# A change to a kernel

A Trainium2 kernel in Tile for eight cores. Each change is traced through the code before it is run; then its result is given, and at the end why.

## The inputs

From the reference program:

~~~python
kernel_name = 'mk_seq_postln_d1_jaxref_r8_1ed4a5'
~~~

The reference program's inputs, by name, type and shape, before any split over the cores:

~~~text
L0_attn_u: bfloat16 [32, 256, 128]
L0_attn_a_params: bfloat16 [64]
L0_attn_B_w: bfloat16 [128, 128]
L0_attn_C_w: bfloat16 [128, 128]
L0_attn_D: bfloat16 [128]
L0_ffn_router_w: bfloat16 [128, 8]
L0_ffn_router_b: bfloat16 [8]
L0_ffn_sw1: bfloat16 [128, 256]
L0_ffn_sb1: bfloat16 [256]
L0_ffn_sw2: bfloat16 [256, 128]
L0_ffn_sb2: bfloat16 [128]
L0_ffn_rw1: bfloat16 [8, 128, 256]
L0_ffn_rb1: bfloat16 [8, 256]
L0_ffn_rw2: bfloat16 [8, 256, 128]
L0_ffn_rb2: bfloat16 [8, 128]
~~~

## The kernel

This version passes the check below.

~~~python
import math
import ml_dtypes
import numpy as np
from concourse import bass, libnrt, mybir
BF = mybir.dt.bfloat16
F32 = mybir.dt.float32
ALU = mybir.AluOpType
ACTF = mybir.ActivationFunctionType
AX = mybir.AxisListType
ET = mybir.EngineType
NB = 4
S = 256
D = 128
H = 256
E = 8
EPS = 1e-5
ORDER = """
L1_0_0 L1_0_1 EVD2 EVD4 Z1 G_0_0 EV6 UC2 V2 UT3 SQ1 W2 ZT1 L1_0_2 UC3 VAR1 ST2 LG0 V3 G_0_1 MX0 L1_0_3 W3 GT2 G_0_2
L1_0_4 EXS0 G_0_3 EPS1 EO0_0_1 MK0 ST3 TANH0 G_0_4 POW1 L1_0_5 DEN0 Z2 REC0 G_0_5 L1_0_6 EXM0 DG1 ROT8 SQ2 ZS0 MKE0
L1_0_7 ZR0 ZT2 GT3 WT0 EV8 BC1 XW0_0_1 G_0_6 VAR2 L1_0_8 X1 G_0_7 WTT0 EPS2 WTC0 G_0_8 L1_1_0 POW2 Z3 WB0 G_1_0 LG1
L1_1_1 DG2 MX1 SQ3 L1_1_2 L1_1_3 EXS1 ZT3 MK1 ZI0 TANH1 G_1_1 VAR3 BC2 DEN1 EPS3 REC1 G_1_2 POW3 L1_1_8 EXM1 X2
EO0_2_3 G_1_3 MKE1 ZS1 DG3 L1_1_4 G_1_8 ZR1 XW0_2_3 L1_1_5 LG2 G_1_4 L2S0 MX2 L1_1_6 WT1 G_1_5 ADD0_2_3 EXS2 MK2
WTT1 BC3 TANH2 G_1_6 WTC1 DEN2 L1_1_7 WB1 REC2 ZI1 X3 G_1_7 L1_2_0 EXM2 L1_2_1 ZS2 MKE2 G_2_0 L2S1 ZR2 L1_2_2
HP0_6_7 WT2 HD0_4_5 G_2_1 WTT2 L1_2_3 ADD0_0_1 G_2_2 WTC2 L1_2_8 WB2 L2P0_4_5 G_2_3 L1_2_4 G_2_8 L1_2_5 EO2_0_1
G_2_4 G_2_5 L1_2_6 XW2_0_1 L1_2_7 G_2_6 L2P0_6_7 G_2_7 LG3 L1_3_8 BN0 L1_3_0 G_3_8 MX3 L1_3_1 AG0 EXS3 G_3_0 HD1_6_7
HP1_2_3 L1_3_2 G_3_1 L1_3_3 HD1_4_5 L2P1_6_7 TANH3 G_3_2 HD1_0_1 L2P1_4_5 G_3_3 DEN3 EO3_0_1 RS0 REC3 PW0 HD2_6_7
L2P1_2_3 HP2_2_3 EXM3 L2P1_0_1 NB0 ZS3 HD2_4_5 NO0 EO3_2_3 ZR3 BN1 L1_3_4 ZI2 MK3 G_3_4 L2P2_4_5 AG1 MKE3 RS1 WT3
ADD2_0_1 PW1 XW3_0_1 WTT3 L2S2 L2P2_6_7 XW3_2_3 L1_3_5 NO1 L1_3_6 G_3_5 L1_3_7 L2P2_2_3 WTC3 G_3_6 F0 EO3_4_5 G_3_7
BN2 EO3_6 TL AG2 ZI3 XW3_6 L2S3 ADD3_2_3 RS2 XW3_4_5 EO3_7 PW2 ADD3_0_1 XW3_7 ADD3_6 ADD3_4_5 NB2 ADD3_7 NO2 BN3 AG3
F1 RS3 NO3
"""
def input_shard_spec():
    return {"L0_attn_u": (("core_a", "core_b", "hbm"), None, None)}
def _hi_lo(x):
    hi = x.astype(ml_dtypes.bfloat16)
    lo = (x - hi.astype(np.float64)).astype(ml_dtypes.bfloat16)
    return hi, lo
def _constants():
    n = np.arange(128)
    k = np.arange(64)
    f = np.zeros((128, 128))
    f[:64] = np.sqrt(2 / 128) * np.cos(2 * np.pi * np.outer(k, n) / 128)
    f[64:] = -np.sqrt(2 / 128) * np.sin(2 * np.pi * np.outer(k, n) / 128)
    f[0] = np.sqrt(1 / 128)
    f[64] = np.sqrt(1 / 128) * (-1.0) ** n
    jf = np.concatenate([f[64:], -f[:64]], 0)
    ft = np.concatenate([f.T, jf.T], 1)
    sine = np.zeros((128, 128))
    sine[:63] = -2 * np.sin(2 * np.pi * np.outer(np.arange(1, 64), np.arange(128) % 64) / 128)
    shi, slo = _hi_lo(sine)
    ident = np.eye(128).astype(ml_dtypes.bfloat16)
    v = -np.ones(128) / np.sqrt(128)
    v[127] += 1
    refl = np.eye(128) - 2 * np.outer(v, v) / (v @ v)
    q = (np.eye(128) - 1 / 128) @ refl
    q[:, 127] = 0
    hz = refl.copy()
    hz[:, 127] = 0
    hhi, hlo = _hi_lo(hz)
    first = np.concatenate([shi, slo], 1)[:64]
    second = np.concatenate([*_hi_lo(ft), ident, *_hi_lo(q)], 1)
    third = np.concatenate([hhi, hlo, hz.T.astype(ml_dtypes.bfloat16)], 1)
    return [np.ascontiguousarray(a) for a in (first, second, third)]
def kernel(tc, ins, outs):
    nc = tc.nc
    consts = [nc.inline_tensor(a, name=f"const{i}") for i, a in enumerate(_constants())]
    with (
        tc.sbuf_pool(name="keep", bufs=1) as keep,
        tc.sbuf_pool(name="work", bufs=4) as work,
        tc.sbuf_pool(name="hid", bufs=19) as hid,
        tc.psum_pool(name="ph", bufs=3) as psh,
        tc.psum_pool(name="pz", bufs=2) as psz,
        tc.psum_pool(name="pm", bufs=3) as psm,
    ):
        widths = [2, 1, 1]
        every = [keep.tile([128, 8, 256 * w], BF, name=f"every{c}") for c, w in enumerate(widths)]
        mine = [keep.tile([128, w, 2, 128], BF, name=f"mine{c}") for c, w in enumerate(widths)]
        with tc.collective(
            replica_groups=[list(range(8))],
            shared_outs=[t[:] for t in every],
            sems=3,
        ) as cc:
            if True:
                _body(tc, nc, ins, consts, keep, work, hid, psh, psz, psm, every, mine, cc, outs[0])
def _body(tc, nc, ins, consts, keep, work, hid, psh, psz, psm, every, mine, cc, out):
    g = lambda k: ins[k]
    mm = nc.tensor.matmul
    def gm(o, lhsT, rhs, start, stop=True):
        mm(o, lhsT=lhsT, rhs=rhs, start=start, stop=stop, skip_group_check=True)
    def pm(shape, dt=F32):
        return psm.tile(shape, dt, tag="m", name="m")
    def ph_(shape, dt=F32):
        return psh.tile(shape, dt, tag="h", name="h")
    def pz(shape, dt=F32):
        return psz.tile(shape, dt, tag="z", name="z")
    def sb(shape, dt, name):
        return keep.tile(shape, dt, name=name)
    with tc.manual_schedule():
        tt = sb([128, S], F32, "tt")
        nc.gpsimd.iota(tt[:], pattern=[[1, S]], base=0, channel_multiplier=0, allow_small_or_imprecise_dtypes=True)
        cw_sb = sb([128, 128], BF, "cw_sb")
        nc.gpsimd.dma_start(out=cw_sb[:], in_=g("L0_attn_C_w")[:, :])
        c1 = sb([64, 256], BF, "c1")
        nc.sync.dma_start(out=c1[:], in_=consts[0][:, :])
        a_sb = sb([64, 1], BF, "a_sb")
        nc.sync.dma_start(out=a_sb[:], in_=g("L0_attn_a_params").rearrange("(p o) -> p o", o=1))
        b_sb = sb([128, 128], BF, "b_sb")
        nc.sync.dma_start(out=b_sb[:], in_=g("L0_attn_B_w")[:, :])
        c2 = sb([128, 896], BF, "c2")
        nc.sync.dma_start(out=c2[:, 0:640], in_=consts[1][:, 0:640])
        u = g("L0_attn_u")
        u_sb = [sb([128, 2, 2, 128], BF, f"u{c}") for c in range(2)]
        def load_u(c, eng=nc.sync):
            eng.dma_start(
                out=u_sb[c][:],
                in_=u[2 * c : 2 * c + 2].rearrange("b (p j) d -> p b (j d)", j=2),
            )
        load_u(0)
        nc.sync.dma_start(out=c2[:, 640:896], in_=consts[1][:, 640:896])
        d_sb = sb([128, 1], BF, "d_sb")
        nc.gpsimd.dma_start(out=d_sb[:], in_=g("L0_attn_D").rearrange("(p o) -> p o", o=1))
        load_u(1)
        c3 = sb([128, 384], BF, "c3")
        nc.sync.dma_start(out=c3[:], in_=consts[2][:, :])
        wraw = sb([128, 9, H], BF, "wraw")
        rwraw = sb([128, E], BF, "rwraw")
        w1t = sb([128, 9, H], BF, "w1t")
        rwt = sb([128, 2, E], BF, "rwt")
        warm = sb([128, 1], F32, "warm")
        nc.vector.memset(warm[:], 0.0)
        idle = sb([128, 512], BF, "idle")
        nc.vector.memset(idle[:], 0.0)
        half = sb([128, 4], F32, "half")
        nc.vector.memset(half[:, 0:2], 0.5)
        nc.vector.memset(half[:, 2:4], -0.5)
        epsv = sb([128, 1], F32, "epsv")
        nc.vector.memset(epsv[:], EPS)
        one = sb([128, 1], F32, "one")
        nc.vector.memset(one[:], 1.0)
        hpi = sb([128, 1], F32, "hpi")
        nc.vector.memset(hpi[:], math.pi / 2)
        ones = sb([128, 128], BF, "ones")
        nc.vector.memset(ones[:], 1.0 / 128)
        onesf = sb([128, 128], BF, "onesf")
        nc.vector.memset(onesf[:], 1.0)
        nc.vector.memset(rwt[:], 0.0)
        rmat = sb([128, 128], BF, "rmat")
        nc.vector.memset(rmat[:], 0.0)
        nc.scalar.activation(warm[:], warm[:], ACTF.Sin)
        nc.vector.tensor_scalar(tt[:], tt[:], -2.0 / math.pi, None, op0=ALU.mult)
        nc.sync.dma_start(out=wraw[:, 0:4], in_=g("L0_ffn_rw1")[0:4].rearrange("e d h -> d e h"))
        nc.sync.dma_start(out=wraw[:, 4:8], in_=g("L0_ffn_rw1")[4:8].rearrange("e d h -> d e h"))
        nc.sync.dma_start(out=wraw[:, 8], in_=g("L0_ffn_sw1")[:, :])
        nc.sync.dma_start(out=rwraw[:], in_=g("L0_ffn_router_w")[:, :])
        nc.sync.dma_start(out=w1t[127:128, 0:8], in_=g("L0_ffn_rb1").rearrange("(o e) h -> o e h", o=1))
        nc.sync.dma_start(out=w1t[127:128, 8], in_=g("L0_ffn_sb1").rearrange("(o h) -> o h", o=1))
        nc.sync.dma_start(out=rwt[127:128, 0], in_=g("L0_ffn_router_b").rearrange("(o h) -> o h", o=1))
        w2 = sb([128, 9, 2, 128], BF, "w2")
        nc.sync.dma_start(out=w2[:, 8], in_=g("L0_ffn_sw2").rearrange("(p j) d -> p j d", j=2))
        for h in range(2):
            es = slice(4 * h, 4 * h + 4)
            nc.sync.dma_start(out=w2[:, es], in_=g("L0_ffn_rw2")[es].rearrange("e (p j) d -> p e j d", j=2))
        nc.sync.dma_start(out=rmat[0:8, :], in_=g("L0_ffn_rb2")[:, :])
        nc.sync.dma_start(out=rmat[8:9, :], in_=g("L0_ffn_sb2").rearrange("(o h) -> o h", o=1))
        x1T = [sb([128, 2, 128], BF, f"x1T{b}") for b in range(NB)]
        wt = [sb([128, 2, 128], BF, f"wt{b}") for b in range(NB)]
        hhi, hlo, hr = (c3[:, 128 * i : 128 * i + 128] for i in range(3))
        fhi, flo = c2[:, 0:256], c2[:, 256:512]
        ident, qhi, qlo = (c2[:, 128 * i : 128 * i + 128] for i in range(4, 7))
        spin_ps = psz.tile([128, 512], F32, tag="z", name="z")
        def spin(n, w=512):
            for _ in range(n):
                gm(spin_ps[:, :w], idle[:, 0:128], idle[:, :w], True)
        uT = [sb([128, S], BF, f"uT{b}") for b in range(NB)]
        uT_ps = {}
        def load_uT(b, copy=True, pool=pm):
            t_ps = pool([128, 2, 128], BF)
            for j in range(2):
                nc.tensor.transpose(t_ps[:, j], u_sb[b // 2][:, b % 2, j], ident)
            uT_ps[b] = t_ps
            if copy:
                copy_uT(b)
        def copy_uT(b, eng=nc.scalar.copy):
            eng(uT[b][:].rearrange("d (p j) -> d j p", j=2), uT_ps[b][:])
        spin(5)
        om_ps = pm([128, 1])
        gm(om_ps[:], c1[:, 0:128], a_sb[:], True, False)
        gm(om_ps[:], c1[:, 128:256], a_sb[:], False)
        q, sg, at = (sb([128, 1], F32, n) for n in ("q", "sg", "at"))
        nc.vector.tensor_scalar(sg[:], om_ps[:], 0.0, 0.5, op0=ALU.is_ge, op1=ALU.subtract)
        nc.vector.tensor_scalar(q[:], om_ps[:], sg[:], 0.5, op0=ALU.mult, op1=ALU.add)
        nc.vector.reciprocal(q[:], q[:])
        spin(2)
        nc.scalar.activation(at[:], q[:], ACTF.Arctan, scale=-1.0, bias=one[:])
        nc.vector.tensor_scalar(at[:], at[:], math.pi / 4, sg[:], op0=ALU.add, op1=ALU.mult)
        fb_ps = pm([128, 256])
        gm(fb_ps[:], b_sb[:], fhi, True, False)
        gm(fb_ps[:], b_sb[:], flo, False)
        load_uT(0, False)
        load_uT(1, False, ph_)
        ct_ps = pm([128, 128])
        gm(ct_ps[:], cw_sb[:], qhi, True, False)
        gm(ct_ps[:], cw_sb[:], qlo, False)
        spin(1)
        fb = sb([128, 256], BF, "fb")
        cthi = sb([128, 128], BF, "cthi")
        ctlo = sb([128, 128], BF, "ctlo")
        mt = sb([128, 2, 128], BF, "mt")
        qf = sb([128, 128], F32, "qf")
        amat = sb([128, 128], BF, "amat")
        nt = sb([128, S], mybir.dt.int32, "nt")
        ph = sb([128, S], F32, "ph")
        ph2 = sb([128, S], F32, "ph2")
        cs = sb([128, 2, S], F32, "cs")
        nc.vector.tensor_scalar(nt[:], tt[:], at[:], None, op0=ALU.mult)
        nc.vector.scalar_tensor_tensor(ph[:], tt[:], at[:], nt[:], op0=ALU.mult, op1=ALU.subtract)
        nc.vector.scalar_tensor_tensor(ph2[:], ph[:], -1.0, ph[:], op0=ALU.mult, op1=ALU.max)
        nc.scalar.copy(fb[:], fb_ps[:])
        copy_uT(0)
        tp = 2 * math.pi * (1 - 2.0**-22)
        nc.scalar.activation(cs[:, 1], ph[:], ACTF.Sin, scale=tp)
        nc.scalar.activation(cs[:, 0], ph2[:], ACTF.Sin, scale=-tp, bias=hpi[:])
        nc.vector.tensor_copy(cthi[:], ct_ps[:])
        nc.gpsimd.tensor_tensor(qf[:], qhi, qlo, op=ALU.add)
        qd = sb([128, 128], F32, "qd")
        nc.gpsimd.tensor_tensor(qd[:], qf[:], d_sb[:].broadcast_to([128, 128]), op=ALU.mult)
        nc.gpsimd.tensor_tensor(amat[:], qd[:], qf[:], op=ALU.add)
        def preset(b):
            nc.gpsimd.memset(x1T[b][:], 1.0)
            nc.gpsimd.memset(wt[b][:], 0.0)
            nc.gpsimd.memset(wt[b][:, :, 8:9], 1.0)
        preset(0)
        def rotate(lo):
            n = min(2, 9 - lo)
            p = (pz if lo in (2, 4) else ph_)([128, 2, H])
            for t, w in enumerate((hhi, hlo)):
                gm(p[:, 0:n], w, wraw[:, lo : lo + n], t == 0, t == 1)
            st_[0]["rot", lo] = p
        def evac(lo, eng=nc.scalar.copy):
            n = min(2, 9 - lo)
            eng(w1t[0:127, lo : lo + n], st_[0]["rot", lo][0:127, 0:n])
        def rotate_router():
            p = ph_([128, E])
            gm(p[:], hhi, rwraw[:], True, False)
            gm(p[:], hlo, rwraw[:], False)
            nc.vector.tensor_copy(rwt[0:127, 0], p[0:127])
            nc.vector.tensor_tensor(rwt[0:127, 1], p[0:127], rwt[0:127, 0], op=ALU.subtract)
        st_ = [dict() for _ in range(NB)]
        def V(b):
            v_ps = pm([128, 2, S])
            for i in range(2):
                gm(v_ps[:, i], fb[:, 128 * i : 128 * i + 128], uT[b][:], i == 0)
            st_[b]["v"] = v_ps
        def W(b):
            w = work.tile([128, 2, S], F32, name="w")
            nc.vector.tensor_tensor(w[:], st_[b]["v"][:], cs[:], op=ALU.mult)
            st_[b]["w"] = w
        def ST(b):
            w = st_[b]["w"]
            st = work.tile([128, S], F32, name="st")
            nc.vector.tensor_tensor_scan(st[:], w[:, 0], w[:, 1], 0.0, op0=ALU.add, op1=ALU.add)
            st_[b]["st"] = st
        def GT(b):
            st = st_[b]["st"]
            gt = work.tile([128, 2, S], BF, name="gt")
            if b == 0:
                nc.gpsimd.tensor_tensor(gt[:, 1, 128:], st[:, 128:], cs[:, 1, 128:], op=ALU.mult)
                nc.vector.tensor_tensor(gt[:, 0], st[:], cs[:, 0], op=ALU.mult)
                nc.vector.tensor_tensor(gt[:, 1, :128], st[:, :128], cs[:, 1, :128], op=ALU.mult)
            else:
                nc.gpsimd.tensor_tensor(gt[:], st[:].unsqueeze(1).broadcast_to([128, 2, S]), cs[:], op=ALU.mult)
            st_[b]["gt"] = gt
        def Z(b):
            gt = st_[b]["gt"]
            zp = pm([128, 2, S])
            z = zp[:, 0]
            gm(z, amat[:], uT[b][:], True, False)
            gm(z, mt[:, 0], gt[:, 0], False, False)
            gm(z, mt[:, 1], gt[:, 1], False)
            st_[b].update(bc=zp[:, 1], zj=z.rearrange("d (p j) -> d j p", j=2))
        def SQ(b):
            sq = work.tile([128, 2, 128], BF, name="sq")
            nc.scalar.activation(sq[:], st_[b]["zj"], ACTF.Square)
            st_[b]["sq"] = sq
        def ZT(b):
            zt = work.tile([128, 2, 128], F32, name="zt")
            nc.scalar.copy(zt[:], st_[b]["zj"])
            st_[b]["zt"] = zt
        def VAR(b):
            bc, sq = st_[b]["bc"], st_[b]["sq"]
            for j in range(2):
                gm(bc[:, j : j + 1], sq[:, j], ones[:, 0:1], False)
        def EPS_(b):
            rs = work.tile([128, 2], F32, name="rs")
            nc.vector.tensor_scalar(rs[:], st_[b]["bc"][:, 0:2], EPS, None, op0=ALU.add)
            st_[b]["rs1"] = rs
        def POW(b):
            rs = st_[b]["rs1"]
            nc.gpsimd.tensor_tensor(rs[:], rs[:], half[:, 2:4], op=ALU.pow)
        def DG(b):
            dg = work.tile([128, 2, 128], BF, name="dg")
            nc.gpsimd.tensor_tensor(
                dg[:],
                ident.unsqueeze(1).broadcast_to([128, 2, 128]),
                st_[b]["rs1"][:].unsqueeze(2).broadcast_to([128, 2, 128]),
                op=ALU.mult,
            )
            st_[b]["dg"] = dg
        def BC(b):
            gm(st_[b]["bc"], onesf[:], st_[b]["dg"][:].rearrange("p j t -> p (j t)"), True)
        def X(b):
            sc = st_[b]["bc"][0:127].rearrange("d (j p) -> d j p", j=2)
            nc.vector.tensor_tensor(x1T[b][0:127], st_[b]["zt"][0:127], sc, op=ALU.mult)
        def ln1_first():
            bc, sq = st_[0]["bc"], st_[0]["sq"]
            gm(bc, ones[:], sq[:].rearrange("d j p -> d (j p)"), False)
            std = work.tile([128, 2, 128], F32, name="std")
            nc.scalar.activation(std[:], bc.rearrange("d (j p) -> d j p", j=2), ACTF.Abs_reciprocal_sqrt, bias=epsv[:])
            nc.scalar.activation(warm[:], std[:, 0, 0:1], ACTF.Gelu)
            nc.vector.tensor_tensor(x1T[0][0:127], st_[0]["zj"][0:127], std[0:127], op=ALU.mult)
        def LG(b):
            lg = pm([128, 2, E])
            for k in range(2):
                for t in range(2):
                    gm(lg[:, k], x1T[b][:, k], rwt[:, t], k == 0 and t == 0, t == 1)
            st_[b]["lg"] = lg
        def MX(b):
            m8 = work.tile([128, 2, 8], F32, name="m8")
            for k in range(2):
                nc.vector.max(m8[:, k], st_[b]["lg"][:, k])
            st_[b]["m8"] = m8
        def EXS(b):
            ex = work.tile([128, 2, E], F32, name="ex")
            nc.vector.tensor_tensor(
                ex[:], st_[b]["lg"][:], st_[b]["m8"][:, :, 0:1].broadcast_to([128, 2, E]), op=ALU.subtract
            )
            st_[b]["ex"] = ex
        def MK(b):
            mk = work.tile([128, 2, E], F32, name="mk")
            nc.vector.tensor_tensor(
                mk[:], st_[b]["lg"][:], st_[b]["m8"][:, :, 1:2].broadcast_to([128, 2, E]), op=ALU.is_ge
            )
            st_[b]["mk"] = mk
        def TANH(b):
            ex = st_[b]["ex"]
            nc.scalar.activation(ex[:], ex[:], ACTF.Tanh, scale=0.5)
        def DEN(b):
            den = work.tile([128, 2, E], F32, name="den")
            nc.vector.tensor_scalar(den[:], st_[b]["ex"][:], -1.0, 1.0, op0=ALU.mult, op1=ALU.add)
            st_[b]["den"] = den
        def REC(b):
            den = st_[b]["den"]
            nc.vector.reciprocal(den[:], den[:])
        def EXM(b):
            ex = st_[b]["ex"]
            nc.vector.scalar_tensor_tensor(ex[:], ex[:], 1.0, st_[b]["den"][:], op0=ALU.add, op1=ALU.mult)
        def ZS(b):
            zs = work.tile([128, 2], F32, name="zs")
            nc.vector.tensor_reduce(zs[:], st_[b]["ex"][:], axis=AX.X, op=ALU.add)
            st_[b]["zs"] = zs
        def MKE(b):
            mk = st_[b]["mk"]
            nc.vector.tensor_tensor(mk[:], mk[:], st_[b]["ex"][:], op=ALU.mult)
        def ZR(b):
            zs = st_[b]["zs"]
            nc.vector.reciprocal(zs[:], zs[:])
        def WT(b):
            nc.vector.tensor_tensor(
                wt[b][:, :, 0:8], st_[b]["mk"][:], st_[b]["zs"][:].unsqueeze(2).broadcast_to([128, 2, E]), op=ALU.mult
            )
        def WTT(b):
            wT_ps = pm([128, 2, 128], BF)
            for k in range(2):
                nc.tensor.transpose(wT_ps[:, k], wt[b][:, k], ident)
            st_[b]["wT_ps"] = wT_ps
        def WTC(b):
            wT = work.tile([128, 2, 128], BF, name="wT")
            nc.vector.tensor_copy(wT[:], st_[b]["wT_ps"][:])
            st_[b]["wT"] = wT
        def WB(b):
            wd = nc.dram_tensor(f"wd{b}", [8, 256], BF)
            nc.sync.dma_start(out=wd[:, :], in_=st_[b]["wT"][0:8].rearrange("e k t -> e (k t)"))
            wb = work.tile([128, 8, 256], BF, name="wb")
            nc.sync.dma_start(out=wb[:], in_=wd[:, :].unsqueeze(0).broadcast_to([128, 8, 256]))
            st_[b]["wb"] = wb
        def L1(b, e):
            p = ph_([128, 2, 256])
            we = w1t[:, e].rearrange("d (q j) -> d j q", j=2)
            for j in range(2):
                gm(p[:, j], we[:, j], x1T[b][:].rearrange("d j p -> d (j p)"), j == 0)
            st_[b]["hp", e] = p
        def G(b, e):
            p = st_[b]["hp", e]
            if e == 8:
                h = work.tile([128, 2, 256], BF, name="hs")
                st_[b]["hs"] = h
                dst = h[:]
            else:
                if ("h", e // 2) not in st_[b]:
                    st_[b]["h", e // 2] = hid.tile([128, 2, 2, 256], BF, name="h")
                dst = st_[b]["h", e // 2][:, e % 2]
            nc.scalar.activation(dst, p[:], ACTF.Gelu)
        def HW(b, es, eng):
            i, n = es[0] % 2, len(es)
            h = st_[b]["h", es[0] // 2][:, i : i + n]
            eng.tensor_tensor(
                h, h, st_[b]["wb"][:, es[0] : es[0] + n].unsqueeze(2).broadcast_to([128, n, 2, 256]), op=ALU.mult
            )
        def ZI(b):
            z2 = psz.tile([128, 2, 128], F32, tag="z", name="z")
            for k in range(2):
                gm(z2[:, k], x1T[b][:, k], hr, k == 0, False)
                gm(z2[:, k], st_[b]["wT"][:, k], rmat[:], False, False)
            st_[b]["z2"] = z2
        def l2(b, e, dst, first=False):
            h = st_[b]["hs"] if e == 8 else st_[b]["h", e // 2][:, e % 2]
            for k in range(2):
                for j in range(2):
                    gm(
                        dst[:, k],
                        h[:, j, 128 * k : 128 * k + 128],
                        w2[:, e, j],
                        first and k == 0 and j == 0,
                        j == 1,
                    )
        def L2(b, es):
            for e in es:
                l2(b, e, st_[b]["z2"])
        def EO(b, es):
            t = pm([128, 2, 2, 128])
            for i, e in enumerate(es):
                l2(b, e, t[:, i], first=i == 0)
            st_[b]["eo", es] = t
        def XW(b, es):
            n = len(es)
            xw = work.tile([128, 2, 2, 128], BF, name="xw")
            nc.vector.tensor_tensor(
                xw[:, :n],
                st_[b]["eo", es][:, :n],
                wt[b][:, :, es[0] : es[0] + n].rearrange("p k e -> p e k").unsqueeze(3).broadcast_to([128, n, 2, 128]),
                op=ALU.mult,
            )
            st_[b]["xw", es] = xw
        def ADD(b, es):
            for i in range(len(es)):
                gm(
                    st_[b]["z2"][:].rearrange("p k d -> p (k d)"),
                    ident,
                    st_[b]["xw", es][:, i].rearrange("p k d -> p (k d)"),
                    False,
                )
        def BN(b):
            st6 = work.tile([128, 2, 6], F32, name="st6")
            for k in range(2):
                nc.vector.bn_stats(st6[:, k], st_[b]["z2"][:, k])
            st_[b]["st6"] = st6
        def AG(b):
            mv = work.tile([128, 2, 2], F32, name="mv")
            for k in range(2):
                nc.vector.bn_aggr(mv[:, k], st_[b]["st6"][:, k])
            st_[b]["mv"] = mv
        def RS(b):
            rs = work.tile([128, 2], F32, name="rs2")
            if b == NB - 1:
                nc.scalar.activation(rs[:], st_[b]["mv"][:, :, 1], ACTF.Abs_reciprocal_sqrt, bias=epsv[:])
            else:
                nc.vector.tensor_scalar(rs[:], st_[b]["mv"][:, :, 1], EPS, None, op0=ALU.add)
            st_[b]["rs"] = rs
        def PW(b):
            rs = st_[b]["rs"]
            nc.gpsimd.tensor_tensor(rs[:], rs[:], half[:, 2:4], op=ALU.pow)
        def NB_(b):
            nb = work.tile([128, 2], F32, name="nb")
            nc.vector.scalar_tensor_tensor(
                nb[:], st_[b]["mv"][:, :, 0], -1.0, st_[b]["rs"][:], op0=ALU.mult, op1=ALU.mult
            )
            st_[b]["nb"] = nb
        def NO(b, act):
            o = mine[max(b - 1, 0)][:, b if b < 2 else 0]
            z2, mv, rs = st_[b]["z2"], st_[b]["mv"], st_[b]["rs"]
            for k in range(2):
                if act:
                    nc.scalar.activation(
                        o[:, k], z2[:, k], ACTF.Identity, scale=rs[:, k : k + 1], bias=st_[b]["nb"][:, k : k + 1]
                    )
                else:
                    nc.vector.tensor_scalar(
                        o[:, k], z2[:, k], mv[:, k, 0:1], rs[:, k : k + 1], op0=ALU.subtract, op1=ALU.mult
                    )
        def finish(c):
            w = mine[c].shape[1]
            b0 = (0, 2, 3)[c]
            src = mine[c][:].rearrange("p b k d -> p (b k d)")
            o = out.rearrange("(r b) (p j) d -> p r b (j d)", r=8, j=2)
            for arm in tc.SwitchCoreId([ET.Pool, ET.SP], n=128):
                rank = arm.logical % 8
                base = arm.logical - rank
                phys0 = libnrt.logical_to_physical_core_id(base, arm.node_id_4)
                pa0 = libnrt.PhysicalAddress.from_phys(phys0, node_id=arm.node_id_4)
                if rank == 0:
                    cc.wait_entry_barrier(synchronizes=[every[c][:]])
                    total = sum(
                        bin(libnrt.get_dma_mask_from_physical(libnrt.logical_to_physical_core_id(base + r, arm.node_id_4), phys0)).count("1")
                        for r in range(1, 8)
                    )
                    nc.sync.dma_start(out=o[:, 0, b0 : b0 + w], in_=src.rearrange("p (b x) -> p b x", b=w))
                    cc.wait_inc(cc.sems[c], total, acquire=[every[c][:]])
                    for b in range(w):
                        nc.sync.dma_start(
                            out=o[:, 1:8, b0 + b],
                            in_=every[c][:, 1:8].rearrange("p r (b x) -> p r b x", b=w)[:, :, b],
                        )
                else:
                    cc.remote_dma(
                        every[c][:, rank],
                        src,
                        remote_sem=cc.sems[c],
                        pid=pa0.pnc,
                        routing_id=pa0.rid,
                        dma_engine_mask=libnrt.get_dma_mask_from_physical(int(arm) % 128, phys0),
                    )
        V(0)
        for i in (1, 0):
            if i:
                st_[0]["w"] = work.tile([128, 2, S], F32, name="w")
            nc.vector.tensor_tensor(st_[0]["w"][:, i], st_[0]["v"][:, i], cs[:, i], op=ALU.mult)
            if i:
                nc.vector.tensor_tensor(ctlo[:], ct_ps[:], cthi[:], op=ALU.subtract)
        m_ps = pm([128, 2, 128])
        for i in range(2):
            fi = slice(128 * i, 128 * i + 128)
            gm(m_ps[:, i], fhi[:, fi], cthi[:], i == 0, False)
            gm(m_ps[:, i], flo[:, fi], cthi[:], False, False)
            gm(m_ps[:, i], fhi[:, fi], ctlo[:], False)
        copy_uT(1)
        V(1)
        load_uT(2, False, ph_)
        nc.scalar.activation(warm[:], cs[:, 0, 0:1], ACTF.Abs_reciprocal_sqrt, bias=epsv[:])
        nc.scalar.copy(mt[:], m_ps[:])
        rotate(0)
        rotate(2)
        ST(0)
        GT(0)
        for b in range(1, NB):
            preset(b)
        rotate(4)
        W(1)
        Z(0)
        SQ(0)
        evac(0)
        rotate(6)
        ST(1)
        GT(1)
        ln1_first()
        rotate_router()
        tail_warm = lambda: nc.scalar.activation(
            warm[:], st_[3]["hs"][:, 0, 0:1], ACTF.Abs_reciprocal_sqrt, bias=epsv[:]
        )
        simple = dict(
            V=V, W=W, ST=ST, GT=GT, Z=Z, SQ=SQ, ZT=ZT, VAR=VAR, EPS=EPS_, POW=POW, DG=DG, BC=BC, X=X, LG=LG, MX=MX,
            EXS=EXS, MK=MK, TANH=TANH, DEN=DEN, REC=REC, EXM=EXM, ZS=ZS, MKE=MKE, ZR=ZR, WT=WT, WTT=WTT, WTC=WTC,
            WB=WB, ZI=ZI, BN=BN, AG=AG, RS=RS, PW=PW, NB=NB_, UT=lambda b: load_uT(b, False), UC=copy_uT, UCD=lambda b: copy_uT(b, nc.vector.tensor_copy), ROT=rotate,
            EV=evac, EVD=lambda b: evac(b, nc.vector.tensor_copy), F=finish,
        )
        act_norm = {t[2:] for t in ORDER.split() if t.startswith("NB")}
        for t in ORDER.split():
            a = t.split("_")
            n = a[0].rstrip("0123456789")
            if a[0] in ("L1", "G"):
                (L1 if a[0] == "L1" else G)(int(a[1]), int(a[2]))
                continue
            if t == "TL":
                tail_warm()
                continue
            es = tuple(int(v) for v in a[1:])
            if a[0].startswith("L2S"):
                L2(int(a[0][3:]), (8,))
                continue
            if a[0].startswith("L2P"):
                L2(int(a[0][3:]), es)
                continue
            b = int(a[0][len(n) :])
            if n in ("HD", "HP"):
                HW(b, es, nc.vector if n == "HD" else nc.gpsimd)
            elif n in ("EO", "XW", "ADD"):
                dict(EO=EO, XW=XW, ADD=ADD)[n](b, es)
            elif n == "NO":
                NO(b, str(b) in act_norm)
            else:
                simple[n](b)
        finish(2)
~~~

## The check

Each version is built for the chip and then run in the instruction-level simulator with its race detector on. The run must end, and the outputs must be finite and agree with the reference within bounds. A version can fail by a data race, a semaphore race, a deadlock, NaN or inf, wrong values, a read of memory that it has not written, or a refusal by the build. The simulator fills memory that was never written with NaN and refuses most reads of bytes that still belong to an earlier tile. Tile gives a tile its slot at its first write; tiles of one tag take their slots in the order in which the code first writes them, while other ready work may be reordered; a deadlock over slots is found when the kernel is built.

## Change 1, to the kernel above

~~~diff
--- before.py
+++ after.py
@@ -15,8 +15,8 @@
 E = 8
 EPS = 1e-5
 ORDER = """
-L1_0_0 L1_0_1 EVD2 EVD4 Z1 G_0_0 EV6 UC2 V2 UT3 SQ1 W2 ZT1 L1_0_2 UC3 VAR1 ST2 LG0 V3 G_0_1 MX0 L1_0_3 W3 GT2 G_0_2
-L1_0_4 EXS0 G_0_3 EPS1 EO0_0_1 MK0 ST3 TANH0 G_0_4 POW1 L1_0_5 DEN0 Z2 REC0 G_0_5 L1_0_6 EXM0 DG1 ROT8 SQ2 ZS0 MKE0
+L1_0_0 L1_0_1 UCD2 EVD4 Z1 G_0_0 EV6 V2 UT3 SQ1 W2 ZT1 L1_0_2 UC3 VAR1 ST2 LG0 V3 G_0_1 MX0 L1_0_3 W3 GT2 G_0_2
+L1_0_4 EXS0 G_0_3 EPS1 EO0_0_1 MK0 ST3 TANH0 G_0_4 POW1 L1_0_5 DEN0 Z2 REC0 G_0_5 L1_0_6 EXM0 DG1 SQ2 ZS0 MKE0
 L1_0_7 ZR0 ZT2 GT3 WT0 EV8 BC1 XW0_0_1 G_0_6 VAR2 L1_0_8 X1 G_0_7 WTT0 EPS2 WTC0 G_0_8 L1_1_0 POW2 Z3 WB0 G_1_0 LG1
 L1_1_1 DG2 MX1 SQ3 L1_1_2 L1_1_3 EXS1 ZT3 MK1 ZI0 TANH1 G_1_1 VAR3 BC2 DEN1 EPS3 REC1 G_1_2 POW3 L1_1_8 EXM1 X2
 EO0_2_3 G_1_3 MKE1 ZS1 DG3 L1_1_4 G_1_8 ZR1 XW0_2_3 L1_1_5 LG2 G_1_4 L2S0 MX2 L1_1_6 WT1 G_1_5 ADD0_2_3 EXS2 MK2
@@ -239,12 +239,16 @@
         def evac(lo, eng=nc.scalar.copy):
             n = min(2, 9 - lo)
             eng(w1t[0:127, lo : lo + n], st_[0]["rot", lo][0:127, 0:n])
-        def rotate_router():
-            p = ph_([128, E])
-            gm(p[:], hhi, rwraw[:], True, False)
-            gm(p[:], hlo, rwraw[:], False)
-            nc.vector.tensor_copy(rwt[0:127, 0], p[0:127])
-            nc.vector.tensor_tensor(rwt[0:127, 1], p[0:127], rwt[0:127, 0], op=ALU.subtract)
+        def rotate_rest():
+            p = pm([128, 2, H])
+            for t, w in enumerate((hhi, hlo)):
+                gm(p[:, 0], w, wraw[:, 8], t == 0, t == 1)
+                gm(p[:, 1, 0:E], w, rwraw[:], False, t == 1)
+            st_[0]["rot", 8] = p
+        def copy_router():
+            p = st_[0]["rot", 8][0:127, 1, 0:E]
+            nc.vector.tensor_copy(rwt[0:127, 0], p)
+            nc.vector.tensor_tensor(rwt[0:127, 1], p, rwt[0:127, 0], op=ALU.subtract)
         st_ = [dict() for _ in range(NB)]
         def V(b):
             v_ps = pm([128, 2, S])
@@ -551,8 +555,10 @@
         rotate(6)
         ST(1)
         GT(1)
+        evac(2, nc.vector.tensor_copy)
+        rotate_rest()
         ln1_first()
-        rotate_router()
+        copy_router()
         tail_warm = lambda: nc.scalar.activation(
             warm[:], st_[3]["hs"][:, 0, 0:1], ACTF.Abs_reciprocal_sqrt, bias=epsv[:]
         )
~~~

### Trace

1. The diff, in order.
 - ORDER line 1: `EVD2` becomes `UCD2` and `UC2` goes, so the copy of `uT_ps[2]` (tag "h") moves from ScalarE to VectorE.
 - ORDER line 2: `ROT8` goes. `EV8` stays in line 3, after `WT0`.
 - `rotate_router` (a tag "h" tile) is replaced by `rotate_rest`, a tag "m" tile `[128, 2, 256]` F32 holding the rotated `wraw[:, 8]` and the router, and by `copy_router`.
 - Main sequence: `evac(2, nc.vector.tensor_copy)` and `rotate_rest()` come before `ln1_first()`, and `copy_router()` after it.

2. Names and data. `evac(2)` reads `rot 2`, written by `rotate(2)`, and fills `w1t[0:127, 2:4]` before `L1_0_2`. `EVD4` and `EV6` remain. `EV8` computes n = min(2, 1) = 1 and reads `st_[0]["rot", 8][0:127, 0:1]`, which is the half holding expert 8, so `w1t[:, 8]` gets the same product as under `ROT8`. `UCD2` parses as n = "UCD", b = 2, and `UCD` is in the dict. It writes all of `uT[2]`, which `V2` reads later. `rwt[127]` still comes from its DMA.

3. Does the shared bank in `rotate_rest` accumulate rightly? The tile is 2 * 256 * 4 = 2048 bytes, one bank. At t = 0 the first matmul has start True and clears the bits of the whole bank on all four quadrants. The second, on `p[:, 1, 0:E]`, has start False and meets clear bits, so it overwrites. At t = 1 both add. The Trainium skill's PSUM page gives this rule, clearing by bank and quadrant, and says matmuls complete in program order. The suspicion closes.

4. Operand legality. `copy_router` has one PSUM input and one SBUF input, both starting at partition 0, and runs on VectorE. `UCD2` reads bf16 PSUM and writes bf16 SBUF on VectorE. The hardware rules allow both.

5. Tag "h", 3 slots. At `L1_0_0` the occupants are uT2, rot6 and rot0, the last released by `evac(0)`. `L1_0_0` takes that slot, `L1_0_1` waits for `UCD2` or `G_0_0`, and neither of those needs `L1_0_1`. With the router and `ROT8` gone, this tag is looser than before.

6. Tag "z", 2 slots: the spin tile, rot2, rot4, then `ZI0`. The earlier `evac(2)` releases rot2 sooner. Nothing tightens.

7. Tag "m", 3 slots. The new tile is released only by its last reader, `EV8`. Does the printed order still fit in what remains? The tiles first written from here on, with their last readers:
 - Z0: the x1T multiply in `ln1_first`.
 - rest: `EV8`.
 - Z1: `X1`, since `bc` is `zp[:, 1]` of the same tile.
 - V2: `W2`. UT3: `UC3`. LG0: `MK0`, after `MX0` and `EXS0`. V3: `W3`. EO0_0_1: `XW0_0_1`. Z2: `X2`.

 At `rotate_rest` the slots of V1 and m_ps are free or are freed by earlier `W(1)` and `mt` copies, so the tile gets one.

8. First trips. rest holds one slot, Z1 a second, and Z0's slot serves V2 once `ln1_first` is done. `UT3` must wait for `W2`. VectorE runs `UCD2`, `EVD4`, `W2`, and V2 needs only `uT[2]` and `fb`, so that wait ends. `LG0` must wait for `UC3`. ScalarE runs `G_0_0`, `EV6`, `SQ1`, `ZT1`, `UC3`, where `SQ1` needs Z1, issued earlier on TensorE. That wait ends too. LG0 takes the third slot.

9. Middle trip, V3. TensorE's order is `LG0 V3 L1_0_3 L1_0_4 ...`. At V3 the three slots hold rest, Z1 and LG0. Which can be released without V3?
 - LG0: its last reader is `MK0`. VectorE's printed order is `ST2`, `MX0`, `W3`, `EXS0`, `EPS1`, `MK0`. `W3` stands before `EXS0` and `MK0`, and it reads `st_[3]["v"]`, the tile V3 has not yet written.
 - rest: `EV8` is on ScalarE after `G_0_3`, `TANH0`, `G_0_5`, `SQ2`. `G_0_3` needs `L1_0_3`, which is behind V3 on TensorE.
 - Z1: `X1` is on VectorE, far behind `W3`, and needs `BC1`, behind V3 on TensorE.
 All three releases stand behind V3. The cycle is V3 -> slot of LG0 -> `MK0` -> `W3` on the VectorE queue -> V3.

10. Is that also true of the earlier code? There rest was absent from this tag. With Z1 and LG0 held, V3 took the third slot, left by UT3 after `UC3`. `EO0_0_1` then took V3's slot after `W3`, and Z2 took LG0's after `MK0`. Three slots sufficed exactly, with ROT8 in tag "h". The new tile removes the one that V3 needed.

11. Could another order break the cycle? `EXS0` and `MK0` do not depend on `W3` by data. If the scheduler moved them ahead of the stalled `W3`, LG0's slot would come free. The body is inside `tc.manual_schedule()` and emits a hand-written ORDER, which points to each engine keeping the written order. The Trainium skill describes VectorE's queue as strict FIFO, so after emission nothing passes `W3`. The remaining doubt is only whether the builder reorders inside this block.

12. Remaining places. Later, `Z2` would need a slot from `XW0_0_1`, which does not depend on Z2, so that one closes. `finish`, the semaphores and the collective are untouched.

13. Weighing. Data, bank sharing and operands close. The fault met first is the slot cycle at V3: one long-lived tile of tag "m", held to `EV8`, leaves LG0 and V3 a single slot while `W3` precedes `MK0`. The forecast is a deadlock found at the build; the version would pass only if the work is reordered.

Verdict before the run: it deadlocks (chance of passing: 27 in 100).

### Result

The version deadlocked.

~~~text
concourse.bass_interp.DeadlockException: Deadlock detected!
Tile m_368 (needed by I-369, InstMatmult from kernel.py::89) is waiting for a slot of tag 'm' (without tag= or offset=, a tile's tag is its name) of pool 'pm' (bufs=3); all of that tag's slots are held by m_316, m_336, m_363.
If the tiles on a line above must be live at the same time, raise bufs= for their tag or give some of them another tag.
Core 0, ins I-370, InstMatmult from kernel.py::89 deadlocked waiting for instruction I-369, InstMatmult from kernel.py::89 to start in instruction I-370
Core 0, ins I-376, InstMatmult from kernel.py::89 deadlocked waiting for instruction I-370, InstMatmult from kernel.py::89 to start in instruction I-376
Core 0, ins I-379, InstTensorTensor from kernel.py::260 deadlocked waiting for instruction I-370, InstMatmult from kernel.py::89 to complete in instruction I-379
Core 0, ins I-379, InstTensorTensor from kernel.py::260 deadlocked waiting for instruction I-369, InstMatmult from kernel.py::89 to complete in instruction I-379
Core 0, ins I-388, InstTensorTensor from kernel.py::338 deadlocked waiting for instruction I-379, InstTensorTensor from concourse/kernels/
~~~

## Trying a fix

Step 9 found it: I-369 and I-370 are the two matmuls of `V3`, and I-379, from line 260, is `W3`. The holders m_316, m_336 and m_363 are, likely, the `rotate_rest` tile, Z1 and LG0. Releasing the first before V3, by an earlier `EV8`, breaks the cycle.

~~~diff
--- before.py
+++ after.py
@@ -16,7 +16,7 @@
 EPS = 1e-5
 ORDER = """
-L1_0_0 L1_0_1 UCD2 EVD4 Z1 G_0_0 EV6 V2 UT3 SQ1 W2 ZT1 L1_0_2 UC3 VAR1 ST2 LG0 V3 G_0_1 MX0 L1_0_3 W3 GT2 G_0_2
+L1_0_0 L1_0_1 UCD2 EVD4 Z1 G_0_0 EV6 EV8 V2 UT3 SQ1 W2 ZT1 L1_0_2 UC3 VAR1 ST2 LG0 V3 G_0_1 MX0 L1_0_3 W3 GT2 G_0_2
 L1_0_4 EXS0 G_0_3 EPS1 EO0_0_1 MK0 ST3 TANH0 G_0_4 POW1 L1_0_5 DEN0 Z2 REC0 G_0_5 L1_0_6 EXM0 DG1 SQ2 ZS0 MKE0
-L1_0_7 ZR0 ZT2 GT3 WT0 EV8 BC1 XW0_0_1 G_0_6 VAR2 L1_0_8 X1 G_0_7 WTT0 EPS2 WTC0 G_0_8 L1_1_0 POW2 Z3 WB0 G_1_0 LG1
+L1_0_7 ZR0 ZT2 GT3 WT0 BC1 XW0_0_1 G_0_6 VAR2 L1_0_8 X1 G_0_7 WTT0 EPS2 WTC0 G_0_8 L1_1_0 POW2 Z3 WB0 G_1_0 LG1
 L1_1_1 DG2 MX1 SQ3 L1_1_2 L1_1_3 EXS1 ZT3 MK1 ZI0 TANH1 G_1_1 VAR3 BC2 DEN1 EPS3 REC1 G_1_2 POW3 L1_1_8 EXM1 X2
 EO0_2_3 G_1_3 MKE1 ZS1 DG3 L1_1_4 G_1_8 ZR1 XW0_2_3 L1_1_5 LG2 G_1_4 L2S0 MX2 L1_1_6 WT1 G_1_5 ADD0_2_3 EXS2 MK2
~~~

`EV8` now follows `EV6` on ScalarE and needs only work already issued, so the rest tile is gone before `UC3`. At V3 only Z1 and LG0 need stay; W2 and `UC3` have freed the third slot. Later tiles of tag "m" meet the same holders as in the passing kernel. The remaining risk is a second fault in the new bank sharing of `rotate_rest`, hidden until now by the deadlock; its flags look right. Chance of passing: 91 in 100.

The patched version passed the check.

The pass confirms that releasing the `rotate_rest` tile before `V3` cures the deadlock; no hidden second fault showed, and the patched version was not run on a chip. The names given to the three holders remain inferences. The rest of the change is kept. `EV8` only moves up ScalarE's order, ahead of `SQ1`. Placing `W3` behind `MK0` is another place to mend, untested here.

## Why change 1 failed

The rule that decides the case is the one in the message: a tile waits while all slots of its tag are held. Here each holder's release stood behind the waiting tile. The kernel before the change has the same `W3`-before-`MK0` order, but `ROT8` drew from tag "h". `V3` therefore had a third slot of tag "m", left by V2 after `W2` or by UT3 after `UC3`.

On a chip. The build stops while the instructions are being ordered, so no program exists and nothing reaches a chip.

The trace in hindsight. The forecast was right, by the right cause. Step 9 decided it, and steps 7 and 8 supplied the live set. Step 10 holds as well: without the new tile, a third slot is left for V3.

Step 11 left open whether the builder reorders VectorE work inside `tc.manual_schedule()`. The message settles this for the case: I-388, from line 338, is the subtraction of `EXS0`, which reads nothing that `W3` writes; it is reported waiting on I-379, so the order held. Step 3's bank sharing, which the deadlock kept from running, passed in the patched version.

To carry over. When a change adds a tile to a pool tag, or holds one there longer, under a hand-written order, list that tag's live tiles at each later first write. Check that some holder's last reader can run without the new tile. Follow its data and the queue order on every engine that it waits for; the chain must not lead back to the waiting first write.
